# A change to a kernel

A Trainium2 kernel in raw Bass. Each change is traced through the code before it is run; then its result is given, and at the end why.

## The inputs

The reference program's inputs, by name, type and shape:

~~~text
x: float32 [32, 128, 128]
ctx_1024: float32 [32, 128, 128]
mask_BxS2_bf1: bool [32, 128]
mask_BxS_ik0: int32 [32, 128]
L0_xattn_Wq: float32 [128, 128]
L0_xattn_bq: float32 [128]
L0_xattn_Wk: float32 [128, 128]
L0_xattn_bk: float32 [128]
L0_xattn_Wv: float32 [128, 128]
L0_xattn_bv: float32 [128]
L0_xattn_Wo: float32 [128, 128]
L0_xattn_bo: float32 [128]
L0_ffn_w_gate: float32 [128, 8]
L0_ffn_w1: float32 [8, 128, 512]
L0_ffn_w2: float32 [8, 512, 128]
L1_xattn_Wq: float32 [128, 1024]
L1_xattn_Wkv: float32 [128, 2048]
L1_xattn_Wout: float32 [1024, 128]
L1_xattn_bout: float32 [128]
L1_ffn_w1: float32 [128, 512]
L1_ffn_b1: float32 [512]
L1_ffn_w2: float32 [512, 128]
L1_ffn_b2: float32 [128]
~~~

## The kernel

This version passes the check below. Parts that the changes do not touch are left out, as marked.

~~~python
import concourse.bass as bass
from concourse import mybir
from contextlib import ExitStack
FP32 = mybir.dt.float32
FP32R = mybir.dt.float32r
BF16 = mybir.dt.bfloat16
U8 = mybir.dt.uint8
U32 = mybir.dt.uint32
I32 = mybir.dt.int32
ALU = mybir.AluOpType
ACT = mybir.ActivationFunctionType
AXX = mybir.AxisListType.X
NB = 32
P = 128
NH = 16
G = 4
NU = NH // G
DH0 = P // NH
DH1 = 64
INNER = NH * DH1
PAIRS = INNER // P
NE = 8
HC = 4
REPS = 4
TILE = 2 * P
REGION = NB * P + TILE
# ... lines 27 to 29 left out
FILL1 = 1e6
# ... lines 31 to 39 left out
def over_steps(engine, step, first, last, ahead, behind=2):
    loop_start = (behind + 1) // 2
    loop_end = (NB - 1 - ahead) // 2
    for n in range(first, 2 * loop_start):
        step(n, n % 2)
    with engine.Fori(loop_start, loop_end) as i:
        step(i * 2, 0)
        step(i * 2 + 1, 1)
    for n in range(2 * loop_end, last + 1):
        step(n, n % 2)
def exists(m):
    return not isinstance(m, int) or 0 <= m < NB
# ... lines 52 to 59 left out
def build(nc, x, ctx_in, mask_keys, mask_queries, wq0, bq0, wk0, bk0, wv0, bv0, wo0, bo0,
          gate_w, moe_w1, moe_w2, wq1, wkv1, wout1, bout1, ffn_w1, ffn_b1, ffn_w2, ffn_b2, out, c_dram, xs, ys):
    ctx = ExitStack()
    with ctx:
        def sb(name, shape, dt=FP32):
            return ctx.enter_context(nc.sbuf_tensor(name, shape, dt))
        def sem(name):
            return ctx.enter_context(nc.semaphore(name))
        ctx.enter_context(nc.allow_non_contiguous_dma(reason="small bias and weight layouts"))
        bank = [ctx.enter_context(nc.psum_tensor(f"bank{i}", [P, 512], FP32)) for i in range(8)]
        S_BANK, T_BANK = bank[0:2], bank[2:4]
        M_BANK, M2_BANK = bank[7], bank[5]
        ident = sb("ident", [P, P])
        ones3 = sb("ones3", [P, P], BF16)
        one1 = sb("one1", [1, 1])
        ones_row = sb("ones_row", [P, 512], BF16)
        expo = sb("expo", [P, 1])
        iota_e = sb("iota_e", [P, NE])
        iota_t = sb("iota_t", [P, NB - 1])
        region = sb("region", [P, NE])
        upper = sb("upper", [P, P], BF16)
        onesb = sb("onesb", [P, P], BF16)
        zero = sb("zero", [P, P])
        X = sb("X", [P, NB, P])
        nat0 = sb("nat0", [P, 4, P])
        wqkT = sb("wqkT", [P, 2, P])
        wv0T = sb("wv0T", [P, P])
        wo0T = sb("wo0T", [P, P])
        bqk = sb("bqk", [P, 2])
        patt = sb("patt", [1, P])
        pcol = sb("pcol", [P, 1])
        brow_f = sb("brow_f", [1, 5, 3, P])
        brow_b = sb("brow_b", [1, 4, 3, P], BF16)
        brow = sb("brow", [P, 4, P], BF16)
        mk_bc = sb("mk_bc", [P, NB * P], U8)
        mk3 = sb("mk3", [3, NB * P], U8)
        mk_rows = sb("mk_rows", [P, NB * P], BF16)
        mq_i = sb("mq_i", [NB, P], I32)
        mq_f = sb("mq_f", [NB, 3, P])
        mq_b = sb("mq_b", [NB, 3, P], BF16)
# ... lines 100 to 106 stand in the diff
        wout = sb("wout", [P, PAIRS, P])
        gw = sb("gw", [P, NE])
        w1 = sb("w1", [P, NE, HC * P])
        w2 = sb("w2", [P, NE, HC, P])
        f1 = sb("f1", [P, HC * P])
        f2 = sb("f2", [P, HC, P])
        fb1 = sb("fb1", [P, HC])
# ... lines 114 to 117 left out
        XN = sb("XN", [P, 2, P])
        CX = sb("CX", [P, 2, P])
        XCT = sb("XCT", [P, 2, 2, P])
        QF = sb("QF", [P, 2, NU, P])
        HF = sb("HF", [P, 2, NU, P])
        QS = sb("QS", [P, 2, NU, P], FP32R)
        QC, KC, PARTS = QF[:, 0, 0, :], QF[:, 1, 0, :], HF[:, 0, :, :]
# ... lines 125 to 130 stand in the diff
        RB = sb("RB", [P, P])
        nmx = sb("nmx", [P, 2, NH])
        den = sb("den", [P, 2, NH])
        rden = sb("rden", [P, 2, NH])
        PR = sb("PR", [P, NU, G * P])
        PT = sb("PT", [P, 2, G * P])
        XND = sb("XND", [P, P])
        XDT = sb("XDT", [P, P])
        H = sb("H", [P, 2, HC, P])
# ... lines 140 to 144 left out
        next_row = sb("next_row", [P, NE])
# ... lines 146 to 150 left out
        topv = sb("topv", [P, 2, NB])
        tope = sb("tope", [P, 2, NB])
        gap = sb("gap", [P, NB])
        egap = sb("egap", [P, NB])
# ... lines 155 to 161 stand in the diff
        XL, XT, YB = (PR[:, k, 0:TILE].rearrange("p (h s) -> p h s", h=2) for k in range(3))
# ... lines 163 to 169 stand in the diff
        c_ready, c_stored, c_loaded = (sem(s) for s in ("c_ready", "c_stored", "c_loaded"))
        parts_ready, out_stored = sem("parts_ready"), [sem("out_stored0"), sem("out_stored1")]
        def wait_apart(engine, *counts):
            counts = [(s, v if isinstance(v, int) else engine.to_reg(v)) for s, v in counts]
            engine.wait_ge(const_ready, 1)
            for s, v in counts:
                wait(engine, s, v)
        def names(prefix, words):
            return {w: sem(f"{prefix}_{w}") for w in words.split()}
        common = "stat var veps rstd xn ctx0 ctx1 tr xct "
        a = names("a", common + "kq v0 qc qh ql kc kh kl kw qw vc qs bd s mx e rd rb t pt0 pt1 pv oT rt oN o x")
        c = names("c", common + "v vc y yc s mx e rd nm t pt0 pt1 pv oT o x")
        rt = names("rt", "stat var veps rstd xn kept tr xct lg lgc top8 topi tope hot chosen cnt place next picked slots "
                         "placed sc0 sc1 zeroed tiles final gap egap")
# ... lines 184 to 187 left out
        x_v = x.rearrange("b s d -> s b d")
        flat_mask = mask_keys.rearrange("b s -> (b s)")
# ... lines 190 to 222 left out
        def scale_pool(pool, s, m, p, g):
            wait(pool, s["rd"], NU * m + g + 1)
            unit = PR[:, g, :].rearrange("p (j k) -> p j k", j=G)
            nc.gpsimd.tensor_tensor(unit, unit, rden[:, p, G * g:G * g + G].unsqueeze(2).broadcast_to([P, G, P]),
                                    ALU.mult).then_inc(s["nm"], 1)
        def diagonal(p):
            first = VZ[:, p, :, 0:DH0]
            (row, (step, count), inner) = first.ap
            return bass.AP(first.tensor, first.offset, [row, [step + DH0, count], inner])
        def scaled_units(n, p):
            return [(n - 1, 1 - p, NU - 1)] + [(n, p, g) for g in range(NU - 1)]
        def spread(m_parity, operand):
            base = 2 * 4 * P * m_parity + 4 * P * operand
            return ys[base:base + 4 * P, :]
        def slots(n, p):
            q = 1 - p
            return [((n, p, k), (n - 1, q, k + 2) if k < 2 else (n, p, k - 2), (n - 1, q, k + 1) if k < 3 else (n, p, 0))
# ... lines 240 to 263 stand in the diff
                        sp.dma_start(KBD[32 * j:32 * j + 32, 1 - p, :, j, :].bitcast(FP32), rows).then_inc(a["bd"], 16)
                    wait_apart(sp, (a["qw"], 32 * (m + 1)))
                    sp.dma_start(QS[:, 1 - p, :, :].bitcast(FP32),
# ... lines 267 to 272 stand in the diff
                    sp.dma_start(spread(p, 1).rearrange("(c o i) s -> c o i s", o=2, i=2),
                                 PARTS[:, 0:2, :].unsqueeze(1).broadcast_to([P, 2, 2, P])).then_inc(a["kw"], 16)
                    wait_apart(sp, (a["ql"], m + 1), (a["qs"], 16 * (m - 1)))
# ... lines 276 to 299 stand in the diff
                    row = nc.s_assert_within(t * TILE + shift, e * REGION, e * REGION + NB * P)
                    wait_apart(sp, (b["tr"], t))
                    sp.dma_start(XL, xs[bass.ds(row, TILE), :].rearrange("(p h) d -> p h d", h=2)).then_inc(b["xl"], 16)
            total = starts[NE]
            wait_apart(sp, (b["tr"], total))
            sp.dma_start(XL, xs[0:TILE, :].rearrange("(p h) d -> p h d", h=2)).then_inc(b["xl"], 16)
# ... lines 306 to 311 left out
                    sp.dma_start(out[n - 2], acc[:, p, :]).then_inc(out_stored[p], 16)
            over_steps(sp, step1, -2, NB + 1, 3)
            sp.wait_ge(out_stored[0], 8 * NB)
            sp.wait_ge(out_stored[1], 8 * NB)
# ... lines 316 to 347 stand in the diff
                    nc.gpsimd.tensor_copy(RB[:].rearrange("p (h d) -> p h d", h=NH),
                                          rden[:, 1 - p, :].unsqueeze(2).broadcast_to([P, NH, DH0])).then_inc(a["rb"], 1)
                if exists(n - 2):
# ... lines 351 to 359 stand in the diff
                    wait_apart(pool, (rt["xn"], n - 1), *([(rt[f"sc{p}"], 2 * loads(n - 4, p))] if exists(n - 4) else []))
                    nc.gpsimd.tensor_copy(XK[:, p, :], XND[:]).then_inc(rt["kept"], 1)
# ... lines 362 to 368 stand in the diff
            pool.wait_ge(rt["final"], 1)
            wait_apart(pool, (b["st"], total * 16))
            def step1(n, p):
                for k, (m, r, g) in enumerate(scaled_units(n, p)):
# ... lines 373 to 378 left out
                    if k == 2 and exists(n + 3):
                        g = n + 3
                        wait_apart(pool, (mix["done"], g - 1))
                        nc.gpsimd.tensor_copy(gidx[:, 1 - p, :].unsqueeze(2), slot[:, :, bass.ds(g, 1)]).then_inc(mix["idx"], 1)
                        wait_apart(pool, (mix["idx"], g + 1))
                        for i in range(2):
                            nc.gpsimd.indirect_dma_start(GY[:, 1 - p, i, :], None, ys,
                                                         bass.IndirectOffsetOnAxis(gidx[:, 1 - p, i:i + 1], 0)).then_inc(mix[f"g{1 - p}"], 16)
# ... lines 387 to 399 stand in the diff
                wait(act, free_sem, free_count)
                k = 2 if both else 1
                nc.scalar.activation(XCT[:, p, 0:k, :], M_BANK[:, 0:k * P].rearrange("p (k s) -> p k s", k=k),
                                     ACT.Copy).then_inc(s["xct"], 1)
            def exponentials(s, m, p, g):
                wait_apart(act, (s["mx"], NU * m + g + 1), (s["t"], NU * (m - 1) + g + 1))
                for j in range(G):
                    h = G * g + j
                    last = nc.scalar.activation(PR[:, g, j * P:(j + 1) * P], S_BANK[g % 2][:, j * P:(j + 1) * P], ACT.Exp,
                                                bias=nmx[:, p, h:h + 1], accum_out=den[:, p, h:h + 1])
                last.then_inc(s["e"], 1)
            def read_PT(s, m, g):
                act.wait_ge(s["t"], NU * m + g + 1)
                wait(act, s["pv"], NU * m + g - 1)
                nc.scalar.activation(PT[:, g % 2, :], T_BANK[g % 2][:], ACT.Copy).then_inc(s["pt1"], 1)
            def step0(n, p):
# ... lines 416 to 420 left out
                if exists(l):
                    act.wait_ge(a["qc"], l + 1)
                    wait(act, a["qw"], 32 * l)
                    nc.scalar.activation(PARTS[:, 2, :].bitcast(FP32R), QC, ACT.Copy).then_inc(a["qh"], 1)
# ... lines 425 to 428 left out
                if exists(n - 1):
                    act.wait_ge(a["pv"], NU * n)
                    wait(act, a["o"], n - 2)
                    nc.scalar.activation(OT0[:, q, :], bank[6][:, 0:P], ACT.Copy).then_inc(a["oT"], 1)
# ... lines 433 to 437 left out
                if exists(m):
                    act.wait_ge(a["v0"], m + 1)
                    wait(act, a["pv"], NU * (m - 1))
# ... lines 441 to 446 stand in the diff
            total = act.value_load(tile_start[0:1, NE:NE + 1], min_val=NE, max_val=MAX_TILES)
            with act.Fori(0, total) as t:
                for k in range(2):
# ... lines 450 to 452 left out
            def step1(n, p):
                q, m = 1 - p, n + 1
                def read_v(half):
                    act.wait_ge(c["v"], 2 * m + half + 1)
                    wait(act, c["pv"], NU * (m - 1))
                    nc.scalar.activation(V1[:, q, 8 * half:8 * half + 8, :], bank[4][:].rearrange("p (h d) -> p h d", h=8),
                                         ACT.Copy).then_inc(c["vc"], 1)
                def read_heads(half):
                    act.wait_ge(c["pv"], NU * (n - 1) + 2 * half + 2)
                    wait(act, c["o"], n - 2)
                    nc.scalar.activation(OT[:, q, 4 * half:4 * half + 4, :].rearrange("p c s -> p (c s)"), bank[5 + half][:],
                                         ACT.Copy).then_inc(c["oT"], 1)
# ... lines 465 to 486 left out
            over_steps(act, step1, -2, NB + 1, 3)
        @block.vector
        def _(dve):
            chain = [0]
            def link(ins):
# ... lines 492 to 532 stand in the diff
                                        AXX, ALU.max, negate=True).then_inc(s["mx"], 1)
            def sums_reciprocal(s, m, p, g):
                dve.wait_ge(s["e"], NU * m + g + 1)
                nc.vector.reciprocal(rden[:, p, G * g:G * g + G], den[:, p, G * g:G * g + G]).then_inc(s["rd"], 1)
            def read_PT(s, m, g):
                dve.wait_ge(s["t"], NU * m + g + 1)
                wait(dve, s["pv"], NU * m + g - 1)
# ... lines 540 to 545 stand in the diff
                    dve.wait_ge(a["e"], NU * n)
                    nc.vector.reciprocal(rden[:, q, :], den[:, q, :]).then_inc(a["rd"], 1)
                if exists(n - 1):
                    read_PT(a, n - 1, 2)
                if exists(n - 4):
                    dve.wait_ge(rt["cnt"], n - 3)
                    nc.vector.tensor_tensor(place[:], M_BANK[:, 0:NE], next_row[:], ALU.add).then_inc(rt["place"], 1)
                    wait(dve, rt["place"], n - 3)
                    nc.vector.tensor_tensor(next_row[:], M_BANK[:, NE:2 * NE], next_row[:], ALU.add).then_inc(rt["next"], 1)
                    nc.vector.tensor_tensor(picked[:], hot1[:], place[:].unsqueeze(1).broadcast_to([P, 2, NE]),
                                            ALU.mult).then_inc(rt["picked"], 1)
# ... lines 557 to 560 left out
                if exists(l):
                    dve.wait_ge(a["kq"], l + 1)
                    nc.vector.scalar_tensor_tensor(KC, bank[4][:, 0:P], bqk[:, 1:2], mk_bc[:, bass.ds(l * P, P)],
                                                   ALU.add, ALU.mult).then_inc(a["kc"], 1)
# ... lines 565 to 592 left out
                    nc.vector.tensor_copy(scat_idx[:, p, :].unsqueeze(2), slot_f[:, :, bass.ds(n - 4, 1)]).then_inc(rt["placed"], 1)
# ... lines 594 to 608 left out
                if exists(n - 3):
                    wait(dve, rt["hot"], n - 2)
                    wait(dve, rt["cnt"], n - 3)
                    nc.vector.tensor_tensor(chosen[:], hot1[:, 0, :], hot1[:, 1, :], ALU.add).then_inc(rt["chosen"], 1)
# ... lines 613 to 618 left out
                if exists(n - 1):
                    dve.wait_ge(a["oT"], n)
                    wait(dve, a["rt"], n)
                    nc.vector.tensor_tensor(OT0[:, q, :], OT0[:, q, :], M2_BANK[:, 2 * P:3 * P], ALU.mult).then_inc(a["oN"], 1)
                if exists(n + 3):
                    norm_dve_apply(dve, a, n + 3, q)
                if exists(n - 1):
                    dve.wait_ge(a["o"], n)
                    xrow = X[:, bass.ds(n - 1, 1), :].rearrange("p o d -> p (o d)")
                    nc.vector.tensor_tensor(xrow, M2_BANK[:, 0:P], xrow, ALU.add).then_inc(a["x"], 1)
            over_steps(dve, step0, -3, NB + 3, 3, 4)
            dve.wait_ge(rt["slots"], NB)
# ... lines 631 to 637 stand in the diff
            link(nc.vector.tensor_tensor(span, place[:].unsqueeze(2).broadcast_to([P, NE, NB - 1]),
                                         iota_t[:].unsqueeze(1).broadcast_to([P, NE, NB - 1]), ALU.is_gt))
            link(nc.vector.tensor_reduce(tiles[:, 0, 0:NE], span, AXX, ALU.add))
            link(nc.vector.memset(tiles[:, 1:3, :], 0.0))
            link(nc.vector.tensor_scalar(tiles[:, 1, 1:NE + 1], tiles[:, 0, 0:NE], 1.0, None, ALU.add))
            now, other, shift = 1, 2, 1
            while shift < NE + 1:
                nc.vector.tensor_copy(tiles[:, other, 0:shift], tiles[:, now, 0:shift])
                link(nc.vector.tensor_tensor(tiles[:, other, shift:], tiles[:, now, shift:], tiles[:, now, 0:NE + 1 - shift], ALU.add))
                now, other, shift = other, now, 2 * shift
            nc.vector.tensor_copy(tile_start[:], tiles[:, now, :])
            link(nc.vector.tensor_scalar(tiles[:, 3, :], tiles[:, now, :], float(TILE), None, ALU.mult))
            link(nc.vector.tensor_tensor(place[:], region[:], tiles[:, 3, 0:NE], ALU.subtract))
# ... lines 651 to 673 left out
            def step1(n, p):
# ... lines 675 to 720 left out
                if exists(n - 2):
                    dve.wait_ge(d["h"], n - 1)
                    wait(dve, d["y"], n - 2)
                    for k in range(HC):
                        last = nc.vector.tensor_scalar(H[:, 0, k, :], bank[4][:, k * P:(k + 1) * P], fb1[:, k:k + 1], 0.0,
# ... lines 726 to 738 left out
                if exists(n - 2):
                    dve.wait_ge(d["y"], n - 1)
                    wait(dve, out_stored[p], loads(n - 4, p))
                    nc.vector.tensor_tensor(acc[:, p, :], bank[7][:, 0:P],
                                            X[:, bass.ds(n - 2, 1), :].rearrange("p o d -> p (o d)"),
                                            ALU.add).then_inc(d["x"], 1)
                if exists(n - 1):
                    dve.wait_ge(c["o"], n)
                    xrow = X[:, bass.ds(n - 1, 1), :].rearrange("p o d -> p (o d)")
                    nc.vector.tensor_tensor(xrow, bank[7][:, 0:P], xrow, ALU.add).then_inc(c["x"], 1)
            over_steps(dve, step1, -2, NB + 1, 3)
        @block.tensor
# ... lines 751 to 779 stand in the diff
                if both:
                    pe.wait_ge(s[f"ctx{p}"], loads(m, p))
                wait(pe, m_free, m_count)
                last = nc.tensor.transpose(M_BANK[:, 0:P], XN[:, p, :], ident[:])
                if both:
                    last = nc.tensor.transpose(M_BANK[:, P:2 * P], CX[:, p, :], ident[:])
                last.then_inc(s["tr"], 1)
            def transpose_unit(s, m, g):
                wait(pe, s["e"] if s is a else s["nm"], NU * m + g + 1)
                wait(pe, s[f"pt{g % 2}"], 2 * m + g // 2)
                for j in range(G):
                    last = nc.tensor.transpose(T_BANK[g % 2][:, j * P:(j + 1) * P], PR[:, g, j * P:(j + 1) * P], ident[:])
# ... lines 792 to 797 stand in the diff
                        waits += [(a["qs"], 16 * (m + 1)), (a["bd"], 16 * G * (m + 1))]
                    wait_apart(pe, *waits)
                    mm(S_BANK[g % 2][:].rearrange("p (j k) -> p j k", j=G), ones3[:],
                       mk_rows[:, bass.ds(m * P, P)].unsqueeze(1).broadcast_to([P, G, P]), start=True, stop=False,
                       skip_group_check=True)
                    mm(S_BANK[g % 2][:], QS[:, p, g, :], KBD[:, p, g, :, :].rearrange("p j s -> p (j s)"),
                       start=False, stop=True, skip_group_check=True).then_inc(a["s"], 1)
                def values(m, p, g):
# ... lines 806 to 809 left out
                    for j in range(G):
                        h = G * g + j
                        last = mm(bank[6][:, 0:P], VZ[:, p, h, :], PT[:, g % 2, j * P:(j + 1) * P],
                                  start=(h == 0), stop=(h == NH - 1))
                    last.then_inc(a["pv"], 1)
# ... lines 815 to 820 left out
                for k, (scored, turned, used) in enumerate(slots(n, p)):
# ... lines 822 to 841 left out
                    if k == 2 and exists(n - 2):
                        wait(pe, rt["xn"], n - 1)
                        wait(pe, *((rt["lgc"], n - 2) if exists(n - 3) else (a["vc"], m)))
                        nc.tensor.transpose(M_BANK[:, 0:P], XND[:], ident[:]).then_inc(rt["tr"], 1)
                    if k == 2 and exists(n - 1):
                        wait(pe, a["rb"], n)
                        wait(pe, a["oN"], n - 1)
                        nc.tensor.transpose(M2_BANK[:, 2 * P:3 * P], RB[:], ident[:]).then_inc(a["rt"], 1)
                    if k == 3 and exists(m):
                        wait(pe, *((rt["xct"], n - 1) if exists(n - 2) else (a["vc"], m)))
                        mm(M_BANK[:, 0:P], XCT[:, q, 1, :], wv0T[:], start=True, stop=False)
                        mm(M_BANK[:, 0:P], ones3[:], brow[:, 0, :], start=False, stop=True).then_inc(a["v0"], 1)
                    if k == 0 and exists(l):
                        project()
                    if k == 3 and exists(n - 1):
                        wait(pe, a["oN"], n)
                        if exists(l):
                            pe.wait_ge(a["xct"], l + 1)
                        else:
                            wait(pe, a["x"], n - 1)
# ... lines 862 to 867 stand in the diff
                for k in range(2):
                    last = nc.tensor.transpose(bank[2][:, k * P:(k + 1) * P], XL[:, k, :], ident[:])
                last.then_inc(b["tr"], 1)
            pe.wait_ge(rt["tiles"], 1)
            starts = [pe.value_load(tile_start[0:1, e:e + 1], min_val=0, max_val=MAX_TILES) for e in range(NE + 1)]
            transpose_tile(0)
            for e in range(NE):
                with pe.Fori(starts[e], starts[e + 1]) as t:
                    pe.wait_ge(b["xt"], t + 1)
                    for k in range(2):
                        pe.wait_ge(b[f"hr{k}"], t)
                        for i in range(HC):
                            last = mm(bank[k][:, i * P:(i + 1) * P], w1[:, e, i * P:(i + 1) * P], XT[:, k, :], start=True, stop=True)
                        last.then_inc(b[f"h{k}"], 1)
                    transpose_tile(t + 1)
                    for k in range(2):
                        pe.wait_ge(b[f"hr{k}"], t + 1)
                        pe.wait_ge(b[f"yc{k}"], t)
                        for i in range(HC):
                            last = mm(bank[4 + k][:, 0:P], H[:, k, i, :], w2[:, e, i, :], start=(i == 0), stop=(i == HC - 1))
# ... lines 888 to 893 stand in the diff
                    if half:
                        pe.wait_ge(c["vc"], 2 * m + 1)
                    else:
                        pe.wait_ge(c["yc"], NU * (m + 1))
                    mm(bank[4][:], XCT[:, q, 1, :], wv1[:, 512 * half:512 * half + 512], start=True, stop=True).then_inc(c["v"], 1)
                def project_y(g):
# ... lines 900 to 902 left out
                    else:
                        pe.wait_ge(c["yc"], NU * m + g)
                        if g == 3 and exists(n - 2):
                            pe.wait_ge(d["hr"], n - 1)
                    for j in range(G):
                        last = mm(bank[4][:, j * P:(j + 1) * P], A[:, G * g + j, :], XCT[:, q, 0, :], start=True, stop=True)
                    last.then_inc(c["y"], 1)
                def scores(m, p, g):
                    wait(pe, c["yc"], NU * m + g + 1)
# ... lines 912 to 917 left out
                def values(m, p, g):
# ... lines 919 to 923 left out
                    for j in range(G):
                        h = G * g + j
                        rows = slice(DH1 * (j % 2), DH1 * (j % 2 + 1))
                        cols = 2 * P * (g % 2) + P * (j // 2)
                        last = mm(bank[5 + g // 2][rows, cols:cols + P], V1[:, p, h, :], PT[:, g % 2, j * P:(j + 1) * P],
                                  start=True, stop=True)
                    last.then_inc(c["pv"], 1)
                for k, (scored, turned, used) in enumerate(slots(n, p)):
# ... lines 932 to 942 left out
                    if k == 2 and exists(n - 2):
# ... lines 944 to 949 left out
                        for kk in range(HC):
                            last = mm(bank[4][:, kk * P:(kk + 1) * P], f1[:, kk * P:(kk + 1) * P], XDT[:], start=True, stop=True)
# ... lines 952 to 1002 left out
    for name, rows in (("expert_inputs", NE * REGION), ("expert_outputs", MAX_TILES * TILE)):
        args.append(nc.dram_tensor(name, (rows, P), FP32, kind="Internal").ap())
# ... lines 1005 to 1007 left out
~~~

## The check

Each version is built for the chip and then run in the instruction-level simulator with its race detector on. The run must end, and the outputs must be finite and agree with the reference within bounds. A version can fail by a data race, a semaphore race, a deadlock, NaN or inf, wrong values, a read of memory that it has not written, or a refusal by the build. The simulator fills memory that was never written with NaN and refuses most reads of bytes that still belong to an earlier tile.

## Change 1, to the kernel above

~~~diff
--- before.py
+++ after.py
@@ -100,7 +100,6 @@
         c_rows = sb("c_rows", [P, NB * P], BF16)
         YT = sb("YT", [P, 2, NH, P])
         VZ = YT
-        nat1 = YT[:, 0, :, :].rearrange("p (i k) s -> p i (k s)", i=2)
         qkT = YT[:, 1, :, :].rearrange("p (i k) s -> p i k s", i=2)
         A = sb("A", [P, NH, P])
         wv1 = sb("wv1", [P, INNER])
@@ -125,6 +124,7 @@
         KBD = sb("KBD", [P, 2, NU, G, P], FP32R)
         wide = sb("wide", [P, 2 * 2 * PAIRS, P])
         XK = wide[:, 0:2, :]
+        nat1 = wide[:, 2 * PAIRS:, :].rearrange("p (i k) s -> p i (k s)", i=2)
         V1 = wide[:, 0:2 * PAIRS, :].rearrange("p (a k) s -> p a (k s)", a=2).rearrange("p a (h d) -> p a h d", h=NH)
         OT = wide[:, 2 * PAIRS:, :].rearrange("p (a k) s -> p a k s", a=2)
         OT0 = sb("OT0", [P, 2, P])
@@ -155,7 +155,6 @@
         gate = sb("gate", [P, 2, NB])
         tiles = sb("tiles", [P, 4, NE + 1])
         tile_start = sb("tile_start", [P, NE + 1], I32)
-        fill_row = sb("fill_row", [P, NE], I32)
         row_shift = sb("row_shift", [P, NE], I32)
         slot_f = sb("slot_f", [P, 2, NB])
         slot = sb("slot", [P, 2, NB], U32)
@@ -163,7 +162,10 @@
         gidx = sb("gidx", [P, 2, 2], U32)
         GY = QF[:, 0, :, :].rearrange("p (a i) s -> p a i s", a=2)
         acc = QF[:, 1, 0:2, :]
-        ld_setup, ld_w0, ld_w1, ld_ffn, ld_x = (sem(s) for s in ("ld_setup", "ld_w0", "ld_w1", "ld_ffn", "ld_x"))
+        ld_bias, ld_mask, ld_w0, ld_w1, ld_ffn = (sem(s) for s in ("ld_bias", "ld_mask", "ld_w0", "ld_w1", "ld_ffn"))
+        ld_bqk, ld_gate, ld_nat1, ld_x0, ld_x = (sem(s) for s in ("ld_bqk", "ld_gate", "ld_nat1", "ld_x0", "ld_x"))
+        vz_zeroed, l1_tr, l1_copy, l1_a, l1_done, rows_clear = (
+            sem(s) for s in ("vz_zeroed", "l1_tr", "l1_copy", "l1_a", "l1_done", "rows_clear"))
         const_ready, pool_self, dve_self = (sem(s) for s in ("const_ready", "pool_self", "dve_self"))
         set_pe, set_copy, rows_moved, bd_zeroed = (sem(s) for s in ("set_pe", "set_copy", "rows_moved", "bd_zeroed"))
         rows_zeroed = sem("rows_zeroed")
@@ -240,24 +242,49 @@
                     for k in range(NU)]
         @block.sync
         def _(sp):
-            for src, i in ((wq0, 0), (wk0, 1), (wv0, 2), (wo0, 3)):
+            for src, i in ((wq0, 0), (wk0, 1)):
                 sp.dma_start(nat0[:, i, :], src).then_inc(ld_w0, 16)
-            sp.dma_start(mq_i[:], mask_queries).then_inc(ld_setup, 16)
-            sp.dma_start(mk_bc[:], flat_mask.partition_broadcast(P)).then_inc(ld_setup, 16)
-            sp.dma_start(mk3[:], flat_mask.partition_broadcast(3)).then_inc(ld_setup, 16)
-            for i, src in enumerate((bv0, bo0, bout1, ffn_b2)):
-                sp.dma_start(brow_f[0:1, i, 0, :], src.unsqueeze(0)).then_inc(ld_setup, 16)
-            for i, src in enumerate((bq0, bk0)):
-                sp.dma_start(bqk[:, i:i + 1], src.unsqueeze(1)).then_inc(ld_setup, 16)
-            for k in range(4):
-                sp.dma_start(X[:, 8 * k:8 * k + 8, :], x_v[:, 8 * k:8 * k + 8, :]).then_inc(ld_x, 16)
-            sp.wait_ge(const_ready, 1)
-            sp.wait_ge(parts_ready, 1)
-            for r in range(3):
-                sp.dma_start(brow[r:r + 1, :, :], brow_b[0:1, :, r, :]).then_inc(rows_moved, 16)
+            sp.dma_start(X[:, 0:2, :], x_v[:, 0:2, :]).then_inc(ld_x0, 16)
+            def early_loads(n):
+                if n == -3:
+                    for i, src in enumerate((bq0, bk0)):
+                        sp.dma_start(bqk[:, i:i + 1], src.unsqueeze(1)).then_inc(ld_bqk, 16)
+                    sp.dma_start(mk_bc[:, 0:4 * P], flat_mask[0:4 * P].partition_broadcast(P)).then_inc(ld_mask, 16)
+                    sp.dma_start(mk3[:], flat_mask.partition_broadcast(3)).then_inc(ld_mask, 16)
+                    for src, i in ((wv0, 2), (wo0, 3)):
+                        sp.dma_start(nat0[:, i, :], src).then_inc(ld_w0, 16)
+                    for i, src in enumerate((bv0, bo0, bout1, ffn_b2)):
+                        sp.dma_start(brow_f[0:1, i, 0, :], src.unsqueeze(0)).then_inc(ld_bias, 16)
+                    sp.dma_start(gw[:], gate_w).then_inc(ld_gate, 16)
+                if n == -1:
+                    sp.wait_ge(const_ready, 1)
+                    sp.wait_ge(parts_ready, 1)
+                    for r in range(3):
+                        sp.dma_start(brow[r:r + 1, :, :], brow_b[0:1, :, r, :]).then_inc(rows_moved, 16)
+                    sp.dma_start(ys[2 * NB * P:, :].rearrange("(k p) d -> p k d", p=P),
+                                 zero[:].unsqueeze(1).broadcast_to([P, 2 * NE, P])).then_inc(rt["zeroed"], 16)
+                if n == 0:
+                    sp.dma_start(w1[:], moe_w1.rearrange("e d h -> d e h")).then_inc(ld_ffn, 16)
+                    sp.dma_start(mq_i[:], mask_queries).then_inc(ld_mask, 16)
+                if n == 1:
+                    sp.dma_start(w2[:], moe_w2.rearrange("e (c p) d -> p e c d", p=P)).then_inc(ld_ffn, 16)
+                if n == 2:
+                    sp.dma_start(nat1[:, 0, :], wq1).then_inc(ld_nat1, 16)
+                    sp.dma_start(nat1[:, 1, :], wkv1[:, 0:INNER]).then_inc(ld_nat1, 16)
+                    sp.dma_start(wv1[:], wkv1[:, INNER:]).then_inc(ld_w1, 16)
+                if n == 3:
+                    sp.dma_start(wout[:], wout1.rearrange("(c p) d -> p c d", p=P)).then_inc(ld_w1, 16)
+                    sp.dma_start(f1[:], ffn_w1).then_inc(ld_ffn, 16)
+                    sp.dma_start(f2[:], ffn_w2.rearrange("(c p) d -> p c d", p=P)).then_inc(ld_ffn, 16)
+                    sp.dma_start(fb1[:], ffn_b1.rearrange("(c p) -> p c", p=P)).then_inc(ld_ffn, 16)
+            def zero_rows(k):
+                rows = xs.rearrange("(e r) d -> r e d", e=NE)[bass.ds(k * P, P)]
+                sp.dma_start(rows, zero[:].unsqueeze(1).broadcast_to([P, NE, P])).then_inc(rows_clear, 16)
             def step0(n, p):
                 if exists(n + 1):
                     m = n + 1
+                    if isinstance(n, int) and m < 2:
+                        sp.wait_ge(bd_zeroed, m + 1)
                     wait_apart(sp, (a["kw"], 16 * (m + 1)), (a["s"], NU * (m - 1)))
                     for j in range(G):
                         rows = spread(1 - p, 1).rearrange("(g j x) s -> j x g s", g=NU, j=G)[j]
@@ -267,6 +294,10 @@
                                  spread(1 - p, 0).rearrange("(g x) s -> x g s", g=NU)).then_inc(a["qs"], 16)
                 if exists(n + 3):
                     load_ctx(sp, a, n + 3, 1 - p)
+                if isinstance(n, int):
+                    early_loads(n)
+                if exists(n):
+                    zero_rows(n)
                 if exists(n + 2):
                     m = n + 2
                     wait_apart(sp, (a["kl"], m + 1), (a["bd"], 16 * G * (m - 1)))
@@ -276,24 +307,17 @@
                     for o in range(2):
                         sp.dma_start(spread(p, 0).rearrange("(c o i) s -> o c i s", o=2, i=2)[o],
                                      PARTS[:, 2 + o, :].unsqueeze(1).broadcast_to([P, 2, P])).then_inc(a["qw"], 16)
-            sp.wait_ge(bd_zeroed, 1)
-            sp.dma_start(ys[2 * NB * P:, :].rearrange("(k p) d -> p k d", p=P),
-                         zero[:].unsqueeze(1).broadcast_to([P, 2 * NE, P])).then_inc(rt["zeroed"], 16)
             over_steps(sp, step0, -3, NB, 3)
             sp.wait_ge(c_ready, 1)
             sp.dma_start(c_dram, mq_b[:]).then_inc(c_stored, 16)
             sp.wait_ge(c_stored, 16)
-            sp.wait_ge(rows_zeroed, 2)
+            sp.wait_ge(rows_zeroed, 5)
             sp.dma_start(c_rows[0:3, :].rearrange("r (b s) -> r b s", b=NB), c_dram.rearrange("b r s -> r b s")).then_inc(c_loaded, 16)
             sp.wait_ge(rt["tiles"], 1)
             starts = [sp.value_load(tile_start[0:1, e:e + 1], min_val=0, max_val=MAX_TILES) for e in range(NE + 1)]
-            for e in range(NE):
-                fill = sp.value_load(fill_row[0:1, e:e + 1], min_val=e * REGION, max_val=e * REGION + NB * P)
-                sp.dma_start(xs[bass.ds(fill, TILE), :].rearrange("(k p) d -> p k d", p=P),
-                             zero[:].unsqueeze(1).broadcast_to([P, 2, P])).then_inc(rt["zeroed"], 16)
             sp.wait_ge(rt["sc0"], NB * 16)
             sp.wait_ge(rt["sc1"], NB * 16)
-            sp.wait_ge(rt["zeroed"], (NE + 1) * 16)
+            sp.wait_ge(rt["zeroed"], 16)
             for e in range(NE):
                 shift = sp.value_load(row_shift[0:1, e:e + 1], min_val=0, max_val=e * REGION)
                 with sp.Fori(starts[e], starts[e + 1]) as t:
@@ -316,32 +340,39 @@
         @block.gpsimd
         def _(pool):
             nc.gpsimd.memset(ident[:], 0.0).then_inc(pool_self, 1)
-            nc.gpsimd.memset(ones_row[:], 0.0)
-            nc.gpsimd.memset(ones3[:], 0.0)
-            nc.gpsimd.memset(brow[:], 0.0).then_inc(pool_self, 1)
-            nc.gpsimd.memset(expo[:], -0.5)
-            nc.gpsimd.iota(iota_e[:], [[1, NE]], base=0, channel_multiplier=0, allow_small_or_imprecise_dtypes=True)
-            nc.gpsimd.iota(iota_t[:], [[TILE, NB - 1]], base=TILE, channel_multiplier=0, allow_small_or_imprecise_dtypes=True)
-            nc.gpsimd.memset(onesb[:], 1.0)
-            nc.gpsimd.memset(upper[:], 1.0).then_inc(pool_self, 1)
-            nc.gpsimd.memset(zero[:], 0.0)
-            nc.gpsimd.iota(next_row[:], [[REGION, NE]], base=0, channel_multiplier=0, allow_small_or_imprecise_dtypes=True)
-            nc.gpsimd.iota(region[:], [[REGION, NE]], base=0, channel_multiplier=0, allow_small_or_imprecise_dtypes=True)
+            nc.gpsimd.memset(patt[0:1, 3:], 0.0)
             for k in range(3):
                 nc.gpsimd.memset(patt[0:1, k:k + 1], bf16_parts(FILL0)[k])
-            nc.gpsimd.memset(patt[0:1, 3:], 0.0)
-            pool.wait_ge(pool_self, 3)
-            nc.gpsimd.memset(ones_row[0:3, :], 1.0)
-            nc.gpsimd.memset(ones3[0:3, :], 1.0).then_inc(pool_self, 1)
-            nc.gpsimd.affine_select(out=upper[:], in_=upper[:], compare_op=ALU.is_gt, fill=0.0, base=0,
-                                    pattern=[[1, P]], channel_multiplier=-1).then_inc(pool_self, 1)
+            nc.gpsimd.memset(one1[:], 1.0)
+            nc.gpsimd.memset(expo[:], -0.5)
+            pool.wait_ge(pool_self, 1)
             nc.gpsimd.affine_select(out=ident[:], in_=ident[:], compare_op=ALU.not_equal, fill=1.0, base=0,
-                                    pattern=[[-1, P]], channel_multiplier=1).then_inc(pool_self, 1)
-            pool.wait_ge(pool_self, 6)
-            nc.gpsimd.memset(one1[:], 1.0).then_inc(const_ready, 1)
-            nc.gpsimd.memset(KBD[:].rearrange("p a g j s -> p (a g j s)").bitcast(FP32), 0.0).then_inc(bd_zeroed, 1)
-            nc.gpsimd.memset(mk_rows[:], 0.0).then_inc(rows_zeroed, 1)
-            nc.gpsimd.memset(c_rows[:], 0.0).then_inc(rows_zeroed, 1)
+                                    pattern=[[-1, P]], channel_multiplier=1).then_inc(const_ready, 1)
+            flat_kbd = KBD[:].rearrange("p a g j s -> p a (g j s)").bitcast(FP32)
+            nc.gpsimd.memset(flat_kbd[:, 0, :], 0.0).then_inc(bd_zeroed, 1)
+            nc.gpsimd.memset(ones3[:], 0.0).then_inc(pool_self, 1)
+            nc.gpsimd.memset(brow[:], 0.0).then_inc(pool_self, 1)
+            def late_constants(n):
+                if n == -2:
+                    pool.wait_ge(pool_self, 3)
+                    nc.gpsimd.memset(ones3[0:3, :], 1.0).then_inc(rows_zeroed, 1)
+                    nc.gpsimd.memset(mk_rows[:].bitcast(FP32), 0.0).then_inc(rows_zeroed, 1)
+                    nc.gpsimd.memset(flat_kbd[:, 1, :], 0.0).then_inc(bd_zeroed, 1)
+                    nc.gpsimd.memset(zero[:], 0.0).then_inc(rows_zeroed, 1)
+                    nc.gpsimd.iota(iota_e[:], [[1, NE]], base=0, channel_multiplier=0, allow_small_or_imprecise_dtypes=True)
+                    nc.gpsimd.iota(iota_t[:], [[TILE, NB - 1]], base=TILE, channel_multiplier=0, allow_small_or_imprecise_dtypes=True)
+                    nc.gpsimd.memset(onesb[:], 1.0)
+                    nc.gpsimd.memset(upper[:], 1.0).then_inc(pool_self, 1)
+                    nc.gpsimd.iota(next_row[:], [[REGION, NE]], base=0, channel_multiplier=0, allow_small_or_imprecise_dtypes=True)
+                    nc.gpsimd.iota(region[:], [[REGION, NE]], base=0, channel_multiplier=0, allow_small_or_imprecise_dtypes=True)
+                    pool.wait_ge(pool_self, 4)
+                    nc.gpsimd.affine_select(out=upper[:], in_=upper[:], compare_op=ALU.is_gt, fill=0.0, base=0,
+                                            pattern=[[1, P]], channel_multiplier=-1).then_inc(rows_zeroed, 1)
+                if n == 0:
+                    nc.gpsimd.memset(ones_row[:].bitcast(FP32), 0.0).then_inc(pool_self, 1)
+                    pool.wait_ge(pool_self, 5)
+                    nc.gpsimd.memset(ones_row[0:3, :], 1.0)
+                    nc.gpsimd.memset(c_rows[:].bitcast(FP32), 0.0).then_inc(rows_zeroed, 1)
             def step0(n, p):
                 if exists(n - 1):
                     wait_apart(pool, (a["rd"], n), (a["rt"], n - 1))
@@ -351,9 +382,11 @@
                     norm_pool(pool, rt, n - 2, p)
                 if exists(n + 3):
                     norm_pool(pool, a, n + 3, 1 - p)
+                if isinstance(n, int):
+                    late_constants(n)
                 for k in (1, 2):
                     if exists(n - 4):
-                        wait_apart(pool, (rt["placed"], n - 3), (rt["kept"], n - 3))
+                        wait_apart(pool, (rt["placed"], n - 3), (rt["kept"], n - 3), (rows_clear, 16 * (n - 3)))
                         nc.gpsimd.indirect_dma_start(xs, bass.IndirectOffsetOnAxis(scat_idx[:, p, k - 1:k], 0), XK[:, p, :],
                                                      None).then_inc(rt[f"sc{p}"], 16)
                 if exists(n - 2):
@@ -362,7 +395,7 @@
             over_steps(pool, step0, -3, NB + 3, 3, 4)
             pool.wait_ge(rt["tiles"], 1)
             total = pool.value_load(tile_start[0:1, NE:NE + 1], min_val=NE, max_val=MAX_TILES)
-            pool.wait_ge(rt["zeroed"], (NE + 1) * 16)
+            pool.wait_ge(rt["zeroed"], 16)
             with pool.Fori(0, total) as t:
                 wait_apart(pool, (b["yc0"], t + 1), (b["yc1"], t + 1))
                 pool.dma_start(ys[bass.ds(t * TILE, TILE), :].rearrange("(p h) d -> p h d", h=2), YB).then_inc(b["st"], 16)
@@ -387,13 +420,10 @@
             over_steps(pool, step1, -3, NB + 1, 3)
         @block.scalar
         def _(act):
-            for t, src in ((nat1[:, 0, :], wq1), (nat1[:, 1, :], wkv1[:, 0:INNER]), (wv1[:], wkv1[:, INNER:]),
-                           (gw[:], gate_w), (wout[:], wout1.rearrange("(c p) d -> p c d", p=P))):
-                act.dma_start(t, src).then_inc(ld_w1, 16)
-            for t, src in ((w1[:], moe_w1.rearrange("e d h -> d e h")),
-                           (w2[:], moe_w2.rearrange("e (c p) d -> p e c d", p=P)), (f1[:], ffn_w1),
-                           (f2[:], ffn_w2.rearrange("(c p) d -> p c d", p=P)), (fb1[:], ffn_b1.rearrange("(c p) -> p c", p=P))):
-                act.dma_start(t, src).then_inc(ld_ffn, 16)
+            for k in range(5):
+                lo, hi = (2, 8) if k == 0 else (6 * k + 2, 6 * k + 8)
+                act.dma_start(X[:, lo:hi, :], x_v[:, lo:hi, :]).then_inc(ld_x, 16)
+            act.dma_start(mk_bc[:, 4 * P:], flat_mask[4 * P:].partition_broadcast(P)).then_inc(ld_x, 16)
             def read_xct(s, m, p, both, free_sem, free_count):
                 M_BANK = M2_BANK if s is a else bank[7]
                 act.wait_ge(s["tr"], m + 1)
@@ -441,6 +471,15 @@
                     nc.scalar.activation(diagonal(q), M_BANK[:, 0:P].rearrange("p (h d) -> p h d", h=NH),
                                          ACT.Copy).then_inc(a["vc"], 1)
             over_steps(act, step0, -3, NB, 3)
+            for t in range(4):
+                act.wait_ge(l1_tr, t + 1)
+                i, k = t // 2, 4 * (t % 2)
+                nc.scalar.activation(qkT[:, i, k:k + 4, :].rearrange("p c s -> p (c s)"), bank[t][:], ACT.Copy).then_inc(l1_copy, 1)
+            for g in range(NU):
+                act.wait_ge(l1_a, g + 1)
+                even_odd = A[:, 8 * (g // 2):8 * (g // 2) + 8, :].rearrange("p (j o) s -> p o j s", o=2)
+                nc.scalar.activation(even_odd[:, g % 2], bank[g][:].rearrange("p (j s) -> p j s", j=G), ACT.Copy,
+                                     scale=float(DH1) ** -0.5).then_inc(l1_done, 1)
             act.wait_ge(rt["gap"], 1)
             nc.scalar.activation(egap[:], gap[:], ACT.Exp).then_inc(rt["egap"], 1)
             act.wait_ge(rt["tiles"], 1)
@@ -492,41 +531,38 @@
                 chain[0] += 1
                 ins.then_inc(dve_self, 1)
                 dve.wait_ge(dve_self, chain[0])
-            dve.wait_ge(set_pe, 2)
-            nc.vector.tensor_copy(wqkT[:].rearrange("p i c -> p (i c)"), bank[1][:, 0:2 * P])
-            nc.vector.tensor_copy(wv0T[:], bank[1][:, 2 * P:3 * P])
-            nc.vector.tensor_copy(wo0T[:], bank[1][:, 3 * P:4 * P])
-            nc.vector.memset(den[:, 0, :], 0.0).then_inc(set_copy, 1)
-            for t in range(2 * PAIRS // 4):
-                dve.wait_ge(set_pe, 3 + t)
-                i, k = t // 2, 4 * (t % 2)
-                nc.vector.tensor_copy(qkT[:, i, k:k + 4, :].rearrange("p c s -> p (c s)"), bank[2 + t % 2][:]).then_inc(set_copy, 1)
-            for g in range(NU):
-                dve.wait_ge(set_pe, 7 + g)
-                even_odd = A[:, 8 * (g // 2):8 * (g // 2) + 8, :].rearrange("p (j o) s -> p o j s", o=2)
-                nc.vector.tensor_scalar(even_odd[:, g % 2], bank[2 + g % 2][:].rearrange("p (j s) -> p j s", j=G),
-                                        float(DH1) ** -0.5, None, ALU.mult).then_inc(set_copy, 1)
-            SETUP_COPIES = 1 + 4 + NU
-            dve.wait_ge(set_copy, SETUP_COPIES)
             link(nc.vector.memset(VZ[:], 0.0))
-            dve.wait_ge(ld_setup, 16 * (5 + 2 + 2))
-            link(nc.vector.tensor_copy(brow_b[:, :, 0, :], brow_f[:, 0:4, 0, :]))
-            link(nc.vector.tensor_tensor(brow_f[:, 0:4, 1, :], brow_f[:, 0:4, 0, :], brow_b[:, :, 0, :], ALU.subtract))
-            link(nc.vector.tensor_copy(brow_b[:, :, 1, :], brow_f[:, 0:4, 1, :]))
-            nc.vector.tensor_tensor(brow_b[:, :, 2, :], brow_f[:, 0:4, 1, :], brow_b[:, :, 1, :],
-                                    ALU.subtract).then_inc(parts_ready, 1)
-            link(nc.vector.tensor_scalar(mq_f[:, 0, :], mq_i[:], -1.0, 1.0, ALU.mult, ALU.add))
-            link(nc.vector.tensor_scalar(mq_f[:, 1, :], mq_f[:, 0, :], -FILL1, None, ALU.mult))
-            link(nc.vector.tensor_copy(mq_b[:, 0, :], mq_f[:, 1, :]))
-            link(nc.vector.tensor_tensor(mq_f[:, 2, :], mq_f[:, 1, :], mq_b[:, 0, :], ALU.subtract))
-            link(nc.vector.tensor_copy(mq_b[:, 1, :], mq_f[:, 2, :]))
-            nc.vector.tensor_tensor(mq_b[:, 2, :], mq_f[:, 2, :], mq_b[:, 1, :], ALU.subtract).then_inc(c_ready, 1)
-            dve.wait_ge(set_pe, 1)
-            link(nc.vector.tensor_copy(pcol[:], bank[0][:, 0:1]))
-            dve.wait_ge(rows_zeroed, 1)
-            nc.vector.tensor_scalar(mk_rows[0:3, :], mk3[:], -1.0, pcol[0:3, 0:1], ALU.add, ALU.mult)
-            link(nc.vector.tensor_scalar(bqk[:, 0:1], bqk[:, 0:1], float(DH0) ** -0.5, None, ALU.mult))
-            dve.wait_ge(ld_x, 64)
+            def weights_and_masks(n):
+                if n == -3:
+                    dve.wait_ge(ld_x0, 16)
+                if n == -2:
+                    dve.wait_ge(set_pe, 1)
+                    nc.vector.tensor_copy(wqkT[:].rearrange("p i c -> p (i c)"), bank[1][:, 0:2 * P]).then_inc(set_copy, 1)
+                    dve.wait_ge(ld_bqk, 32)
+                    dve.wait_ge(ld_mask, 32)
+                    link(nc.vector.tensor_scalar(bqk[:, 0:1], bqk[:, 0:1], float(DH0) ** -0.5, None, ALU.mult))
+                if n == -1:
+                    dve.wait_ge(set_pe, 2)
+                    nc.vector.tensor_copy(wv0T[:], bank[2][:, 0:P])
+                    nc.vector.tensor_copy(wo0T[:], bank[2][:, P:2 * P])
+                    link(nc.vector.tensor_copy(pcol[:], bank[2][:, 2 * P:2 * P + 1]))
+                    dve.wait_ge(ld_bias, 64)
+                    link(nc.vector.tensor_copy(brow_b[:, :, 0, :], brow_f[:, 0:4, 0, :]))
+                    link(nc.vector.tensor_tensor(brow_f[:, 0:4, 1, :], brow_f[:, 0:4, 0, :], brow_b[:, :, 0, :], ALU.subtract))
+                    link(nc.vector.tensor_copy(brow_b[:, :, 1, :], brow_f[:, 0:4, 1, :]))
+                    nc.vector.tensor_tensor(brow_b[:, :, 2, :], brow_f[:, 0:4, 1, :], brow_b[:, :, 1, :],
+                                            ALU.subtract).then_inc(parts_ready, 1)
+                    dve.wait_ge(rows_zeroed, 4)
+                    nc.vector.tensor_scalar(mk_rows[0:3, :], mk3[:], -1.0, pcol[0:3, 0:1], ALU.add, ALU.mult).then_inc(set_copy, 1)
+                    dve.wait_ge(ld_x, 96)
+                if n == 0:
+                    dve.wait_ge(ld_mask, 48)
+                    link(nc.vector.tensor_scalar(mq_f[:, 0, :], mq_i[:], -1.0, 1.0, ALU.mult, ALU.add))
+                    link(nc.vector.tensor_scalar(mq_f[:, 1, :], mq_f[:, 0, :], -FILL1, None, ALU.mult))
+                    link(nc.vector.tensor_copy(mq_b[:, 0, :], mq_f[:, 1, :]))
+                    link(nc.vector.tensor_tensor(mq_f[:, 2, :], mq_f[:, 1, :], mq_b[:, 0, :], ALU.subtract))
+                    link(nc.vector.tensor_copy(mq_b[:, 1, :], mq_f[:, 2, :]))
+                    nc.vector.tensor_tensor(mq_b[:, 2, :], mq_f[:, 2, :], mq_b[:, 1, :], ALU.subtract).then_inc(c_ready, 1)
             def row_max(s, m, p, g):
                 dve.wait_ge(s["s"], NU * m + g + 1)
                 nc.vector.tensor_reduce(nmx[:, p, G * g:G * g + G], S_BANK[g % 2][:].rearrange("p (j k) -> p j k", j=G),
@@ -540,6 +576,8 @@
                 nc.vector.tensor_copy(PT[:, g % 2, :], T_BANK[g % 2][:]).then_inc(s["pt0"], 1)
             def step0(n, p):
                 q, l = 1 - p, n + 2
+                if isinstance(n, int):
+                    weights_and_masks(n)
                 if exists(n):
                     row_max(a, n, p, 0)
                 if exists(n - 1):
@@ -631,7 +669,6 @@
             dve.wait_ge(rt["next"], NB)
             dve.wait_ge(a["x"], NB)
             e_axis = iota_e[:].unsqueeze(1).broadcast_to([P, NB, NE])
-            nc.vector.tensor_copy(fill_row[:], next_row[:])
             nc.vector.tensor_tensor(gap[:], topv[:, 1, :], topv[:, 0, :], ALU.subtract).then_inc(rt["gap"], 1)
             link(nc.vector.tensor_tensor(place[:], next_row[:], region[:], ALU.subtract))
             span = route[3].rearrange("p n e -> p e n")[:, :, 0:NB - 1]
@@ -751,29 +788,41 @@
         def _(pe):
             mm = nc.tensor.matmul
             pe.wait_ge(const_ready, 1)
-            mm(bank[0][:, 0:1], patt[:], one1[:], start=True, stop=True).then_inc(set_pe, 1)
-            pe.wait_ge(ld_w0, 64)
-            for i in range(4):
+            pe.wait_ge(ld_w0, 32)
+            for i in range(2):
                 last = nc.tensor.transpose(bank[1][:, i * P:(i + 1) * P], nat0[:, i, :], ident[:])
             last.then_inc(set_pe, 1)
-            pe.wait_ge(ld_w1, 80)
-            for t in range(2 * PAIRS // 4):
-                i, k = t // 2, 4 * (t % 2)
-                if t >= 2:
-                    pe.wait_ge(set_copy, 1 + t - 1)
-                for j in range(4):
-                    last = nc.tensor.transpose(bank[2 + t % 2][:, j * P:(j + 1) * P], nat1[:, i, (k + j) * P:(k + j + 1) * P], ident[:])
-                last.then_inc(set_pe, 1)
-            for g in range(NU):
-                pe.wait_ge(set_copy, 1 + 4 + max(0, g - 1))
-                for j in range(G):
-                    h = 8 * (g // 2) + 2 * j + g % 2
-                    rows = slice(DH1 * (h % 2), DH1 * (h % 2 + 1))
-                    last = mm(bank[2 + g % 2][:, j * P:(j + 1) * P], qkT[rows, 0, h // 2, :], qkT[rows, 1, h // 2, :],
-                              start=True, stop=True)
-                last.then_inc(set_pe, 1)
-            pe.wait_ge(set_copy, 1 + 4 + NU)
-            pe.wait_ge(rows_moved, 48)
+            def late_weights(n):
+                if n == -2:
+                    pe.wait_ge(set_copy, 1)
+                if n == -1:
+                    pe.wait_ge(ld_w0, 64)
+                    for i in range(2):
+                        nc.tensor.transpose(bank[2][:, i * P:(i + 1) * P], nat0[:, 2 + i, :], ident[:])
+                    mm(bank[2][:, 2 * P:2 * P + 1], patt[:], one1[:], start=True, stop=True).then_inc(set_pe, 1)
+                    pe.wait_ge(rows_moved, 48)
+                    pe.wait_ge(rows_zeroed, 1)
+                    pe.wait_ge(set_copy, 2)
+            def second_layer(n):
+                if n == NB + 1:
+                    pe.wait_ge(ld_nat1, 32)
+                    pe.wait_ge(a["e"], NU * NB)
+                    pe.wait_ge(a["pt0"], 2 * NB)
+                    pe.wait_ge(a["pt1"], 2 * NB)
+                    for t in range(4):
+                        i, k = t // 2, 4 * (t % 2)
+                        for j in range(4):
+                            last = nc.tensor.transpose(bank[t][:, j * P:(j + 1) * P], nat1[:, i, (k + j) * P:(k + j + 1) * P], ident[:])
+                        last.then_inc(l1_tr, 1)
+                if n == NB + 2:
+                    pe.wait_ge(l1_copy, 4)
+                    for g in range(NU):
+                        for j in range(G):
+                            h = 8 * (g // 2) + 2 * j + g % 2
+                            rows = slice(DH1 * (h % 2), DH1 * (h % 2 + 1))
+                            last = mm(bank[g][:, j * P:(j + 1) * P], qkT[rows, 0, h // 2, :], qkT[rows, 1, h // 2, :],
+                                      start=True, stop=True)
+                        last.then_inc(l1_a, 1)
             def transpose_in(s, m, p, both, m_free, m_count):
                 M_BANK = M2_BANK if s is a else bank[7]
                 pe.wait_ge(s["xn"], m + 1)
@@ -792,6 +841,9 @@
                 last.then_inc(s["t"], 1)
             def step0(n, p):
                 q, m, l = 1 - p, n + 1, n + 2
+                if isinstance(n, int):
+                    late_weights(n)
+                    second_layer(n)
                 def scores(m, p, g):
                     waits = [(a["e"], NU * m + g - 1)]
                     if g == 0:
@@ -862,6 +914,7 @@
                         mm(M2_BANK[:, 0:P], OT0[:, q, :], wo0T[:], start=True, stop=False)
                         mm(M2_BANK[:, 0:P], ones3[:], brow[:, 1, :], start=False, stop=True).then_inc(a["o"], 1)
             over_steps(pe, step0, -3, NB + 3, 3, 4)
+            pe.wait_ge(l1_done, NU)
             pe.wait_ge(ld_ffn, 80)
             def transpose_tile(t):
                 pe.wait_ge(b["xl"], t * 16 + 16)
@@ -888,6 +941,7 @@
                         last.then_inc(b[f"y{k}"], 1)
             total = starts[NE]
             pe.wait_ge(c_loaded, 16)
+            pe.wait_ge(ld_w1, 32)
             def step1(n, p):
                 q, m = 1 - p, n + 1
                 def project_v(half):
~~~

### Trace

1. Hunks in diff order.
- `nat1` moves from `YT[:, 0]` to `wide[:, 2 * PAIRS:]`.
- `fill_row` is removed.
- `ld_setup` splits into several semaphores, and `l1_*`, `rows_clear` and `vz_zeroed` are new.
- SP: loads move into `early_loads(n)` for n = -3, -1, 0, 1, 2, 3. `zero_rows` is added, and the `ys` zeroing moves to n = -1.
- Pool: constants are reordered, with `late_constants` at -2 and 0. Scatters gain a `rows_clear` wait.
- ACT: X and `mk_bc` loads, then copies into `qkT` and `A` after its layer-0 loop.
- DVE: `weights_and_masks` at -3 to 0.
- PE: `late_weights` at -2 and -1, `second_layer` at NB+1 and NB+2, then waits on `l1_done` and `ld_w1`.

2. Shapes. `wide` is [P, 32, P], so `wide[:, 16:]` has 16 blocks and `(i k)` with i=2 gives [P, 2, 1024], right for `wq1`. `XK` is blocks 0:2, which is disjoint. `OT` shares blocks 16:32 but belongs to layer 1. The moved view needs no new space.

3. Are X loads complete? ACT issues ranges 2:8, 8:14, 14:20, 20:26, 26:32 plus the `mk_bc` tail, so 6 × 16 = 96. This matches `ld_x, 96` at DVE n = -1, the first step that needs block 2. Blocks 0 and 1 come under `ld_x0, 16`. `ld_mask` is 32 after n = -3 and 48 after `mq_i`, matching its waits.

4. Pool counters. `pool_self`: ident 1, ones3 2, brow 3, upper 4, ones_row 5; the waits are 1, 3, 4, 5. `rows_zeroed`: ones3 rows 1, mk_rows 2, zero 3, upper 4, c_rows 5. PE waits 1, DVE 4, SP 5. The increments come from one engine, and each count reached covers its buffer.

5. PSUM in the prologue. PE writes bank 1 before the loop; DVE copies it at -2 and PE waits `set_copy` 1. Bank 2 is filled at -1, read by DVE, then PE waits `set_copy` 2. `T_BANK` is first used for m = 0, at step 0. These reuses are ordered.

6. Is VZ zero before ACT writes its diagonal? `vz_zeroed` is never used in the printed lines. The memset is linked before every other DVE instruction, and PE reaches `v0` only after `rows_moved, 48`, which follows `parts_ready` from DVE. ACT waits for `v0`, so the chain holds.

7. Is `zero` written before the `ys` DMA at SP n = -1? That DMA follows `const_ready, 1` and `parts_ready, 1`; step 0 of that trip also waited `bd_zeroed, 1`. The memset of `zero` comes after all three of Pool's earlier events: `ident` select, first KBD half, and the norm of m = 1. DVE increments `parts_ready` before its own `wait_ge(rows_zeroed, 4)`. No printed line orders this read after the memset. `norm_pool` and `load_ctx` are left out, yet Pool reaches its norm for m = 2 only after the memset, and DVE's visible apply of m = 2 is later than `parts_ready`. This is a serious candidate for a race. At n = 0, `zero_rows` is safer: SP's `kw` wait for m = 1 follows the `kl` of that m, which the printed parts suggest DVE produces after its wait on 4.

8. Is `brow` cleared before its rows move? The memset precedes Pool's step -3, whose norm feeds DVE's apply of m = 0, which precedes `parts_ready`. That rests on the left-out body of `norm_pool`.

9. Which n values reach `early_loads`? SP calls `over_steps(sp, step0, -3, NB, 3)`, so `behind` is 2. Then `loop_start = (2 + 1) // 2 = 1` and `loop_end = (31 - 3) // 2 = 14`. The Python prologue is `range(-3, 2)`: -3, -2, -1, 0, 1. The body under `engine.Fori(1, 14)` is traced once with `i * 2` and `i * 2 + 1`, covering n = 2..27 as run-time expressions. The epilogue is 28..32.

10. The guard is `if isinstance(n, int): early_loads(n)`. Trips 2 and 3 lie inside the Fori, where n is an expression, so the guard is false at tracing. The branches `n == 2` and `n == 3` emit nothing. No epilogue value is 2 or 3 either. PE, DVE and Pool layer-0 loops use behind 4, giving `loop_start` 2 and a prologue up to 3, but SP keeps the default.

11. Consequences. `ld_nat1` is a new name, incremented only in branch n == 2, so it stays 0. `ld_w1` stays 0 of 32. `ld_ffn` gets 16 at n = 0 and 16 at n = 1, so 32 of 80. The removed ACT loads were the old source of these tensors, and the diff adds no other.

12. Does PE meet the wait? PE's epilogue is `range(28, 36)`, which includes NB + 1 = 33 as an int. There `second_layer` executes `pe.wait_ge(ld_nat1, 32)` against 0 and never proceeds. `l1_tr` is then never raised and ACT stops in its first new copy. PE also never reaches the n = 33..35 work for the last blocks, so `rt["slots"]` cannot reach NB, and DVE and SP stop too.

13. Other new places. Scatter for block m waits `rows_clear, 16 * (m + 1)`, supplied by SP's `zero_rows(m)` for m = 0..31. Those calls run inside the Fori because `exists` accepts an expression. Together the 32 trips clear rows 0..NB*P of each region. Rows above NB*P are unwritten, but a region's tail tile could only reach them when nearly every row goes to one expert; that is after the stall in any case.

14. Ranking. The missing increments are certain on every schedule: a wait for 32 on a semaphore that nothing raises, visible to a build-time check as well. The unordered read of `zero` comes earlier in simulated time and could be reported first if the detector judges by ordering alone, and part of its surroundings is left out. The forecast is a hang at PE's wait on `ld_nat1`, with a data race on `zero` as the main alternative.

Verdict before the run: it deadlocks (chance of passing: 3 in 100).

### Result

The version failed with a semaphore race.

~~~text
SemaphoreRace: SP (I-60) increments semaphore 102:ld_w0 from 32 to 48 and is not ordered after PE (I-4142)'s wait for it >= 32, which can be met by SP (I-52) (incremented it to 16), SP (I-53) (incremented it to 32) and also by SP (I-53) (incremented it to 32) and this update: on hardware the wait may pass after either.
~~~

## Trying a fix

The message sets SP's increment of `ld_w0` from 32 to 48 against PE's wait for 32. The change moved `wv0` and `wo0` to `early_loads(-3)` but kept the counter of `wq0` and `wk0`. SP waits for neither PE nor the first pair, so a late load may supply a counted 16. The second pair needs its own counter; the idle `vz_zeroed` name can become it. The same slip is in `rows_clear`: `zero_rows(31)` may satisfy Pool's wait meant for block 30, so each clear must follow its predecessors. Also, `ld_gate` is never awaited, SP reads `zero` and overwrites `brow` rows without awaiting Pool's memsets, and branches 2 and 3 fall inside SP's `Fori` (steps 7 to 12), so `behind` must be 4.

~~~diff
--- before.py
+++ after.py
@@ -165,6 +165,6 @@
         ld_bias, ld_mask, ld_w0, ld_w1, ld_ffn = (sem(s) for s in ("ld_bias", "ld_mask", "ld_w0", "ld_w1", "ld_ffn"))
         ld_bqk, ld_gate, ld_nat1, ld_x0, ld_x = (sem(s) for s in ("ld_bqk", "ld_gate", "ld_nat1", "ld_x0", "ld_x"))
-        vz_zeroed, l1_tr, l1_copy, l1_a, l1_done, rows_clear = (
-            sem(s) for s in ("vz_zeroed", "l1_tr", "l1_copy", "l1_a", "l1_done", "rows_clear"))
+        ld_w0b, l1_tr, l1_copy, l1_a, l1_done, rows_clear = (
+            sem(s) for s in ("ld_w0b", "l1_tr", "l1_copy", "l1_a", "l1_done", "rows_clear"))
         const_ready, pool_self, dve_self = (sem(s) for s in ("const_ready", "pool_self", "dve_self"))
         set_pe, set_copy, rows_moved, bd_zeroed = (sem(s) for s in ("set_pe", "set_copy", "rows_moved", "bd_zeroed"))
@@ -253,5 +253,5 @@
                     sp.dma_start(mk3[:], flat_mask.partition_broadcast(3)).then_inc(ld_mask, 16)
                     for src, i in ((wv0, 2), (wo0, 3)):
-                        sp.dma_start(nat0[:, i, :], src).then_inc(ld_w0, 16)
+                        sp.dma_start(nat0[:, i, :], src).then_inc(ld_w0b, 16)
                     for i, src in enumerate((bv0, bo0, bout1, ffn_b2)):
                         sp.dma_start(brow_f[0:1, i, 0, :], src.unsqueeze(0)).then_inc(ld_bias, 16)
@@ -260,4 +260,5 @@
                     sp.wait_ge(const_ready, 1)
                     sp.wait_ge(parts_ready, 1)
+                    sp.wait_ge(rows_zeroed, 3)
                     for r in range(3):
                         sp.dma_start(brow[r:r + 1, :, :], brow_b[0:1, :, r, :]).then_inc(rows_moved, 16)
@@ -279,4 +280,5 @@
                     sp.dma_start(fb1[:], ffn_b1.rearrange("(c p) -> p c", p=P)).then_inc(ld_ffn, 16)
             def zero_rows(k):
+                wait_apart(sp, (rows_clear, 16 * k))
                 rows = xs.rearrange("(e r) d -> r e d", e=NE)[bass.ds(k * P, P)]
                 sp.dma_start(rows, zero[:].unsqueeze(1).broadcast_to([P, NE, P])).then_inc(rows_clear, 16)
@@ -308,5 +310,5 @@
                         sp.dma_start(spread(p, 0).rearrange("(c o i) s -> o c i s", o=2, i=2)[o],
                                      PARTS[:, 2 + o, :].unsqueeze(1).broadcast_to([P, 2, P])).then_inc(a["qw"], 16)
-            over_steps(sp, step0, -3, NB, 3)
+            over_steps(sp, step0, -3, NB, 3, 4)
             sp.wait_ge(c_ready, 1)
             sp.dma_start(c_dram, mq_b[:]).then_inc(c_stored, 16)
@@ -797,5 +799,6 @@
                     pe.wait_ge(set_copy, 1)
                 if n == -1:
-                    pe.wait_ge(ld_w0, 64)
+                    pe.wait_ge(ld_w0b, 32)
+                    pe.wait_ge(ld_gate, 16)
                     for i in range(2):
                         nc.tensor.transpose(bank[2][:, i * P:(i + 1) * P], nat0[:, 2 + i, :], ident[:])
~~~

Each weight pair now has a counter whose full 32 is awaited. Every clear is issued after the earlier ones have landed, and SP's prologue reaches 3, so `ld_nat1`, `ld_w1` and `ld_ffn` reach 32, 32 and 80. Pool raises `rows_zeroed` to 3 in step -2, which likely needs nothing from SP's step -1. The main risk is another ordering gap that rests on left-out lines, since the first run stopped early. Chance of passing: 72 in 100.

The patched version passed the check.

The pass shows that no race or hang is left in this check; the patched version was not run on a chip. The patch cures the fault. Chained clears no longer overlap each other. "`behind` must be 4" is false: 3 also gives `loop_start` 2. "each clear must follow its predecessors" is too strong: ordering it after Pool's wait would serve. Whether `zero` and `brow` needed the added `rows_zeroed` wait rests on left-out lines; by step 8 `brow` likely needed none. The instruction that reads `gw`, which the `ld_gate` wait guards, is left out too. No added wait was tested alone.

## Why change 1 failed

The rule is that an increment which a wait does not count is safe if it is ordered after the wait, or after the increments which the wait counts. The loads of `wv0` and `wo0` had neither order.

This agrees with the Trainium skill's DMA page: a DMA's 16 arrives in parts, from engines that finish independently, so parts of a later load can fill the count while an earlier one is incomplete. PE could then transpose `nat0[:, 0:2]` before all of it has landed. Before the change all four loads shared `ld_w0`, but PE waited only for 64, their total, which no partial set can reach.

A chip is exposed too: the page reports stale partitions from DMAs sharing a semaphore. How often it would strike here was not measured.

The trace in hindsight. No step tested `ld_w0`. Step 3 added totals for `ld_x` and `ld_mask`, and step 5 took the bank 1 transposes without their wait. The printed `pe.wait_ge(ld_w0, 32)` beside four increments of 16 showed a wait below the total. `ld_mask` has that shape but is held by `parts_ready`, which follows DVE's wait for 32.

Step 13 has the same gap: it took the `rows_clear` counts as supplied, though `zero_rows(30)` and `zero_rows(31)` were unordered. Its remark on the tail tile is also off: as long as a token's two experts differ, an expert takes at most NB*P = 4096 rows, a whole number of 256-row tiles, so no tile reaches rows above NB*P. No step asked who waits for `ld_gate`.

Steps 9 to 12 follow the code: SP skips n = 2 and 3, so `ld_nat1` stays 0. The race was reported instead; the hang was not run. In the patched version SP's prologue runs from -3 to 3, which removes it. Step 14's remark about a build-time check had no support. Step 7's unordered `zero` read, which was not run alone, is closed there by `rows_zeroed, 3`.

To carry over. When a change adds, moves or splits increments of a semaphore, such as DMA loads in early and late groups, compare each wait with the total of all increments to that semaphore. If the wait is lower, find what orders every increment that it does not count after the wait, or after the increments that the wait counts.
